# A change to a kernel

A Trainium2 kernel in raw Bass. Each change is traced through the code before it is run; then its result is given, and at the end why.

## The inputs

From the reference program:

~~~python
kernel_name = 'mk_prb_d1_jaxref_r4_495c89'
~~~

The reference program's inputs, by name, type and shape:

~~~text
L0_attn_x: float32 [4, 1024, 512]
L0_attn_log_decay: float32 [16]
L0_attn_Wq: float32 [512, 512]
L0_attn_Wk: float32 [512, 512]
L0_attn_Wv: float32 [512, 512]
L0_attn_Wo: float32 [512, 512]
L0_attn_Wg1: float32 [512, 32]
L0_attn_Wg2: float32 [32, 512]
L0_attn_norm_w: float32 [512]
L0_ffn_Wg: float32 [512, 8]
L0_ffn_w1: float32 [8, 512, 2048]
L0_ffn_w2: float32 [8, 2048, 512]
~~~

## The kernel

This version passes the check below. Parts that the changes do not touch are left out, as marked.

~~~python
from contextlib import ExitStack
import concourse.bass as bass
import numpy as np
from concourse import mybir
F32 = mybir.dt.float32
F32R = mybir.dt.float32r
BF16 = mybir.dt.bfloat16
I32 = mybir.dt.int32
U32 = mybir.dt.uint32
ALU = mybir.AluOpType
ACT = mybir.ActivationFunctionType
AX = mybir.AxisListType
P = 128
BATCH, SEQ, D = 4, 1024, 512
TOKENS = BATCH * SEQ
TILES = TOKENS // P
CHUNKS = SEQ // P
DT = D // P
HEADS, HD = 16, 32
HPG = P // HD
# ... lines 21 to 25 left out
WSET = ("q", "k", "v", "o")
EPS = 1e-5
EXPERTS, TOP, FF = 8, 2, 2048
CAP = -(-5 * TOKENS * TOP // (4 * EXPERTS))
SLOT_TILES = CAP // P
FT = FF // P
FPC = 4
FCHUNKS = FT // FPC
QUADS = P // 32
BLOCKS = [4, 1, 1, 4]
LAST = len(BLOCKS) - 1
SPARES = LAST - 1
# ... lines 38 to 43 stand in the diff
PAD_ROWS = max(BLOCKS) * P
DROPPED = 2 * EXPERTS * CAP
UNITS = 8
UNITS_PER_EXPERT = 2 * FT
WEIGHT_UNITS = 4 * DT
def build(nc, x, log_decay, wq, wk, wv, wo, wg1, wg2, norm_w, w_route, w1, w2, out):
    assert sum(BLOCKS) * P == CAP and CAP % P == 0 and set(BLOCKS[1:LAST]) == {1}
    xn_dram = nc.dram_tensor("xn_rows", (TOKENS, D), F32, kind="Internal").ap()
# ... lines 52 to 58 left out
    with ExitStack() as ctx:
        attention_only, experts_only = ExitStack(), ExitStack()
        def sb(name, shape, dt=F32, where=ctx):
            return where.enter_context(nc.sbuf_tensor(name, shape, dt))
        def sem(name):
            return ctx.enter_context(nc.semaphore(name))
        ident = sb("ident", [P, P])
        xg = sb("gathered", [P, 2, D])
        slot_rec = sb("slot_rec", [P, SLOT_TILES, REC])
# ... lines 68 to 77 stand in the diff
        w_hi, w_lo = {}, {}
        for n in "vqk":
            w_hi[n], w_lo[n] = (asb(f"w{n}_{part}", [P, DT, D], F32R) for part in ("hi", "lo"))
        xnT_hi = asb("xnT_hi", [P, DT, GT], F32R)
        xnT_lo = asb("xnT_lo", [P, DT, GT], F32R)
        small_parts = asb("small_parts", [P, DT, 2 * (HD + EXPERTS)], F32R)
        GATE_HI, GATE_LO = slice(0, HD), slice(HD, 2 * HD)
        LOG_HI, LOG_LO = slice(2 * HD, 2 * HD + EXPERTS), slice(2 * HD + EXPERTS, 2 * (HD + EXPERTS))
        LOG_BOTH = slice(LOG_HI.start, LOG_LO.stop)
# ... lines 87 to 97 left out
        before = asb("before", [P, P], BF16)
# ... lines 99 to 113 left out
        update = asb("update", [P, TPG, P])
# ... lines 115 to 130 left out
        taken = asb("taken", [P, EXPERTS])
# ... lines 132 to 134 left out
        over = asb("over", [P, TPG, TOP])
# ... lines 136 to 157 left out
        def esb(name, shape, dt=F32):
            return sb(name, shape, dt, experts_only)
        w1_hi, w1_lo, w2_hi, w2_lo = ([None] * FCHUNKS for _ in range(4))
        def ffn_chunk(c):
            for name, parts in (("w1_hi", w1_hi), ("w1_lo", w1_lo), ("w2_hi", w2_hi), ("w2_lo", w2_lo)):
                parts[c] = esb(f"{name}{c}", [P, FPC, D], F32R)
# ... lines 164 to 169 stand in the diff
            ffn_chunk(c)
        h_hi = [esb(f"h_hi{i}", [P, max(BLOCKS) * P], F32R) for i in range(2)]
        h_lo = [esb(f"h_lo{i}", [P, max(BLOCKS) * P], F32R) for i in range(2)]
        raw = esb("raw_weights", [P, UNITS, D])
        y = esb("y", [P, max(BLOCKS), D])
        x_blocks = esb("x_blocks", [P, D])
        experts_only.close()
        banks = [ctx.enter_context(nc.psum_tensor(f"bank{i}", [P, D], F32)) for i in range(8)]
        proj, sc, o_bank, t_bank = banks[0:2], banks[2:6], banks[6], banks[7]
        y_bank, xt_bank, h_bank = [banks[0], banks[1], banks[6], banks[7]], banks[2:4], banks[4:6]
# ... lines 180 to 182 left out
        LOGITS, COUNTS = slice(0, TPG * 2 * EXPERTS), slice(TPG * 2 * EXPERTS, (3 * TPG + 1) * EXPERTS)
        names = """decays_loaded decay_cols_made small_loaded norm_col_halved consts_made tables_made tables_masked decay_made carry_zero diff_ready
# ... lines 185 to 190 left out
            logits_copied logits_turned logits_read takes_ready counted counts_read slots_ready routed
            attn_w_hi attn_w_lo small_hi small_lo
            table_init pads_init dve_step
            rec_loaded spare_known first_rows_ready gather_rows_ready add_rows_ready exp_ready
# ... lines 195 to 201 stand in the diff
        xn_stored = [sem(f"xn_stored{i}") for i in range(TPG)]
        y_stored = [sem(f"y_stored{i}") for i in range(2)]
        attn_raw_loaded = [sem(f"attn_raw_loaded{i}") for i in range(UNITS)]
        raw_loaded = [sem(f"raw_loaded{i}") for i in range(UNITS)]
        first_gathered = [sem(f"first_gathered{i}") for i in range(BLOCKS[0])]
        x_gathered = [sem(f"x_gathered{i}") for i in range(2)]
        y_added = [sem(f"y_added{i}") for i in range(max(BLOCKS))]
        block = ctx.enter_context(nc.Block(no_gpsimd_drain=True))
        def wait(eng, *pairs):
            for s, v in pairs:
                if v > 0:
                    eng.wait_ge(S[s] if isinstance(s, str) else s, v)
        def spares_of(eng, e):
            wait(eng, ("spare_known", 1))
            return [eng.value_load(spare_used[0:1, i, e:e + 1], min_val=0, max_val=1) for i in range(SPARES)]
        def expert_blocks(eng, e, main, spare, skipped, used=None):
            used = used or spares_of(eng, e)
            main(0)
            for i in range(SPARES):
# ... lines 221 to 228 stand in the diff
                tiles = [(i, nj) for nj in range(1, LAST + 1) for i in range(BLOCKS[nj])]
                return dict(zip(range(5, FT, 2), tiles))
            if j == LAST and follows:
                return dict(zip(range(6, FT, 3), [(i, 0) for i in range(BLOCKS[0])]))
            return {}
        def main_added(counts, e, j):
            return (counts[0] + counts[LAST]) * e + (counts[0] if j else 0)
        HELD = 4
        def held(e, j, f):
            return e == EXPERTS - 1 and j == LAST and f >= FT - HELD
        def h_parts(e, j, f):
            if held(e, j, f) and f >= FT - 2:
                return w1_hi[0][:, f % 2, :], w1_lo[0][:, f % 2, :]
            return h_hi[f % 2], h_lo[f % 2]
        def main_count(e, j):
# ... lines 244 to 250 stand in the diff
            if j == LAST and follows and 5 <= f < 13:
                return [(1, f - 5)]
            return []
        def unit_parts(u):
            c, i = u // 8, u % 8
            hi, lo = (w1_hi, w1_lo) if i < FPC else (w2_hi, w2_lo)
            return hi[c][:, i % FPC, :], lo[c][:, i % FPC, :]
        def unit_source(e, u):
# ... lines 259 to 261 left out
            first = (c * FPC + i % FPC) * P
# ... lines 263 to 282 left out
        def token_cols(xT, i):
            return xT[:, :, i * P:(i + 1) * P].rearrange("p t (q c) -> p t q c", q=QUADS)
        def by_k_tile(blocks):
            return blocks[:, :].rearrange("p (q t c) -> p t q c", q=QUADS, t=DT)
        @block.sync
        def _(sp):
# ... lines 289 to 330 left out
            for u in range(ATTN_UNITS):
# ... lines 332 to 337 left out
                if u == ATTN_UNITS - GROUPS:
# ... lines 339 to 345 left out
                    sp.dma_start(slot_rec[:, spare_cols, :], spare_slots[0]).then_inc(S["rec_loaded"], 16)
# ... lines 347 to 368 left out
            for e in range(EXPERTS):
                for u in range(UNITS if e else 2 * UNITS, UNITS_PER_EXPERT):
                    load_unit(e, u)
                if e < EXPERTS - 1:
                    for u in range(UNITS):
                        load_unit(e + 1, u)
                    sp.wait_ge(S["add_rows_ready"], e + 1)
                    sp.wait_ge(S["exp_ready"], e + 1)
                    sp.dma_start(slot_rec[:, main_cols, :], main_slots[e + 1]).then_inc(S["rec_loaded"], 16)
                    sp.dma_start(slot_rec[:, spare_cols, :], spare_slots[e + 1]).then_inc(S["rec_loaded"], 16)
# ... lines 379 to 385 stand in the diff
            made = [0]
            def const(instruction):
                made[0] += 1
                instruction.then_inc(S["consts_made"], 1)
                pool.wait_ge(S["consts_made"], made[0])
            const(g_.iota(cols_past[:, :], pattern=[[1, P]], base=1, channel_multiplier=0,
                          allow_small_or_imprecise_dtypes=True))
            const(g_.iota(cols_left[:, :], pattern=[[-1, P]], base=P - 1, channel_multiplier=0,
# ... lines 394 to 398 left out
            const(g_.affine_select(out=ident[:, :], in_=ident[:, :], compare_op=ALU.not_equal, fill=1.0,
                                   base=0, pattern=[[-1, P]], channel_multiplier=1))
# ... lines 401 to 410 left out
            const(g_.affine_select(out=before[:, :], in_=ones_f[:, :], compare_op=ALU.is_gt, fill=0.0,
                                   base=0, pattern=[[1, P]], channel_multiplier=-1))
            blocks = same_head[:, :].rearrange("p (h e) -> p h e", e=HD)
            const(g_.affine_select(out=blocks, in_=ones_f[:, :].rearrange("p (h e) -> p h e", e=HD),
                                   compare_op=ALU.is_ge, fill=0.0, base=0, pattern=[[-HD, HPG], [0, HD]],
                                   channel_multiplier=1))
            const(g_.affine_select(out=blocks, in_=blocks, compare_op=ALU.is_ge, fill=0.0, base=HD - 1,
                                   pattern=[[HD, HPG], [0, HD]], channel_multiplier=-1))
# ... lines 419 to 422 left out
            def decayed_k(u):
                pool.wait_ge(S["k_ready"], u + 1)
                pool.wait_ge(S["decay_made"], 1)
                wait(pool, ("kd_turned", u))
                n = carried_chunks(u)
                g_.tensor_tensor(by_chunk(kdT[:, :])[:, 0:n, :], by_chunk(kT[:, :])[:, 0:n, :],
                                 k_decay[:, u % GROUPS, :].unsqueeze(1).to_broadcast([P, n, P]), ALU.mult).then_inc(S["kdT_ready"], 1)
            def decayed_q(u):
                pool.wait_ge(S["q_ready"], u + 1)
                pool.wait_ge(S["decay_made"], 1)
                wait(pool, ("attended", u))
                g_.tensor_tensor(by_chunk(qdT[:, :]), by_chunk(qT[:, :]), decay_cols(q_decay[:, u % GROUPS, :]),
                                 ALU.mult).then_inc(S["qd_ready"], 1)
            def mask_tables(first, behind):
                pool.wait_ge(S["tables_made"], behind)
                g_.affine_select(out=intra_decay[:, first:behind, :], in_=intra_decay[:, first:behind, :],
                                 compare_op=ALU.is_ge, fill=0.0, base=0, pattern=[[0, behind - first], [1, P]],
                                 channel_multiplier=-1).then_inc(S["tables_masked"], 1)
            pool.wait_ge(S["attn_w_hi"], UNITS + DT)
            const(g_.memset(slot_rec[:, :, :], 0.0))
            for j, n in enumerate(BLOCKS):
                const(g_.iota(slot_rec[:, COLUMN[j]:COLUMN[j] + n, 0:1].rearrange("p j o -> p (j o)"),
                              pattern=[[P, n]], base=TOKENS, channel_multiplier=1,
                              allow_small_or_imprecise_dtypes=True))
            unused = slot_rec[:, :, :].rearrange("p j r -> p (j r)")
            parts = [(0, by_expert[:, 0:MAIN, :].rearrange("e (p j) r -> p e (j r)", p=P))]
            for i in range(SPARES):
                rows = slice(MAIN + i * P, MAIN + (i + 1) * P)
                parts.append((COLUMN[1 + i] * REC, by_expert[:, rows, :].rearrange("e p r -> p e r")))
            for first, slots in parts:
                values = unused[:, first:first + slots.shape[2]]
                pool.dma_start(slots, values.unsqueeze(1).to_broadcast([P, EXPERTS, slots.shape[2]])
# ... lines 455 to 473 left out
            def first_gathers():
# ... lines 475 to 477 left out
                for i in range(BLOCKS[0]):
                    pool.indirect_dma_start(y[:, i, :], None, xn_dram[:, :],
                                            bass.IndirectOffsetOnAxis(ap=first_row[:, i:i + 1], axis=0),
                                            bounds_check=TOKENS - 1, oob_is_err=False).then_inc(first_gathered[i], 16)
# ... lines 482 to 507 left out
            def gather(e, j, only=None):
                for i in range(BLOCKS[j]) if only is None else only:
                    nth, col = FIRST[j] + i, COLUMN[j] + i
                    if e > 0 or nth >= BLOCKS[0] + 2:
                        wait(pool, ("x_turned", SLOT_TILES * e + nth - 1))
                    for q in range(QUADS):
                        pool.indirect_dma_start(xg[:, nth % 2, q * P:(q + 1) * P], None, xn_pieces,
# ... lines 515 to 532 stand in the diff
            for s in y_stored:
                pool.wait_ge(s, 16 * TILES // 2)
            pool.wait_ge(S["pads_init"], 16)
            pool.wait_ge(S["gather_rows_ready"], 1)
            for e in range(EXPERTS):
                for j in range(1, LAST + 1):
                    gather(e, j)
                pool.wait_ge(S["add_rows_ready"], e + 1)
                for j in range(LAST):
# ... lines 542 to 554 left out
        def _(act):
# ... lines 556 to 561 left out
            a.activation(chunk_decay[:, :], ld_col[:, :], ACT.Exp, scale=float(P)).then_inc(S["decay_made"], 1)
# ... lines 563 to 571 left out
            def weights_high(n, ts=range(DT)):
                if n == "o":
                    act.wait_ge(S["norm_col_halved"], 1)
                for t in ts:
                    u = WSET.index(n) * DT + t
                    act.wait_ge(attn_raw_loaded[u % UNITS], 16 * (u // UNITS + 1))
                    scale = norm_col[:, t:t + 1] if n == "o" else 1.0
# ... lines 579 to 597 left out
            def split_high(e, u):
# ... lines 599 to 607 left out
                a.copy(unit_parts(u)[0], raw[:, u % UNITS, :]).then_inc(S["ffn_hi"], 1)
            def oT_high(u):
                act.wait_ge(S["normed_ready"], u + 1)
                act.wait_ge(S["attn_w_lo"], WEIGHT_UNITS)
                wait(act, ("out_projected", TPG * (u // GROUPS)))
                a.copy(oT_hi[:, u % GROUPS, :], normed[:, :]).then_inc(S["oT_hi_made"], 1)
# ... lines 614 to 621 left out
            a.copy(small_parts[:, :, GATE_HI], small_raw[:, :, 0:HD]).then_inc(S["small_hi"], 1)
            a.copy(small_parts[:, :, LOG_HI], small_raw[:, :, HD:]).then_inc(S["small_hi"], 1)
            decay_tables(range(2 * HPG))
            weights_high("v")
            a.copy(g2_hi[:, :], g2_raw[:, :]).then_inc(S["small_hi"], 1)
# ... lines 627 to 634 left out
            silu_v(TPG - 1)
            def first_high(i):
                act.wait_ge(S["x_turned"], i + 1)
                a.copy(xT_hi[0][:, :, i * P:(i + 1) * P],
# ... lines 639 to 645 stand in the diff
                a.copy(kd[:, 0:n, :], by_chunk(t_bank[:, :])[:, 0:n, :]).then_inc(S["kd_ready"], 1)
            copy_kd(0)
            for u in range(ATTN_UNITS):
                g, i = u // GROUPS, u % GROUPS
                act.wait_ge(S["gate_projected"], u + 1)
                wait(act, ("gated_ready", u))
                a.activation(tanh_g[:, :], gate_bank(u)[:, :], ACT.Tanh, scale=0.5).then_inc(S["tanh_ready"], 1)
# ... lines 653 to 680 left out
            oT_high(ATTN_UNITS - 2)
            first_high(3)
            oT_high(ATTN_UNITS - 1)
            def expert(e, follows):
# ... lines 685 to 695 stand in the diff
                        act.wait_ge(S["h_done"], main_count(e, j) + f + 1)
                        a.activation(h_parts(e, j, f)[0][:, 0:n * P], h_bank[f % 2][:, 0:n * P], ACT.Relu).then_inc(S["h_hi_ready"], 1)
                        if f in turn:
                            i, nj = turn[f]
                            turned_high(SLOT_TILES * e + SLOT_TILES * (nj == 0) + FIRST[nj] + i, nj, i)
                        for de, u in split_units(j, f, follows):
                            split_high(e + de, u)
                        if j == 0 and f == 9:
                            act.wait_ge(S["rec_loaded"], 32 * (e + 1))
# ... lines 705 to 720 stand in the diff
        def _(dve):
            v_ = nc.vector
            steps = [0]
            def step(instruction):
# ... lines 725 to 727 left out
            def norm_pair(pair):
                j = pair % 2 * 2
                for i in (j, j + 1):
                    dve.wait_ge(x_in_loaded[i], 16 * (pair // 2 + 1))
                    last = v_.bn_stats(stats[:, i, :], x_in[:, i, :])
# ... lines 733 to 735 left out
                v_.tensor_scalar(var_eps[:, j:j + 2], moments[:, j:j + 2, 1], EPS, None, ALU.add).then_inc(S["var_ready"], 1)
            def normalise(t):
                j = t % TPG
                dve.wait_ge(S["rstd_ready"], t // 2 + 1)
                wait(dve, (xn_stored[j], 16 * (t // TPG)), ("xn_turned", t - TPG + 1))
                v_.tensor_scalar(xn[:, j, :], x_in[:, j, :], moments[:, j, 0:1], rstd[:, j:j + 1],
                                 ALU.subtract, ALU.mult).then_inc(S["xn_ready"], 1)
            def xnT_low(t):
# ... lines 744 to 746 left out
                v_.tensor_tensor(xnT_lo[:, :, cols], turned_xn(t), xnT_hi[:, :, cols].bitcast(F32), ALU.subtract).then_inc(S["xnT_lo_made"], 1)
# ... lines 748 to 777 left out
            def choose(g):
# ... lines 779 to 781 left out
                for t in range(TPG):
                    last = v_.max(ranked[:, t, :], logits[:, t, :])
# ... lines 784 to 789 left out
                for t in range(TPG):
                    last = v_.max_index(rank_no[:, t, :], ranked[:, t, :], logits[:, t, :])
# ... lines 792 to 811 left out
            def states(u):
# ... lines 813 to 820 left out
                if g % 2 == 0:
                    step(v_.scalar_tensor_tensor(state[:, 2, :], update[:, 0, :], decay, update[:, 1, :], ALU.mult, ALU.add))
                    step(v_.scalar_tensor_tensor(state[:, 3, :], state[:, 2, :], decay, update[:, 2, :], ALU.mult, ALU.add))
                    last = v_.scalar_tensor_tensor(carry[:, i, :], state[:, 3, :], decay, update[:, 3, :], ALU.mult, ALU.add)
                else:
                    step(v_.scalar_tensor_tensor(state[:, 1, :], carry[:, i, :], decay, update[:, 0, :], ALU.mult, ALU.add))
                    step(v_.scalar_tensor_tensor(state[:, 2, :], state[:, 1, :], decay, update[:, 1, :], ALU.mult, ALU.add))
                    last = v_.scalar_tensor_tensor(state[:, 3, :], state[:, 2, :], decay, update[:, 2, :], ALU.mult, ALU.add)
# ... lines 829 to 843 left out
            def oT_low(u):
                dve.wait_ge(S["oT_hi_made"], u + 1)
                v_.tensor_tensor(oT_lo[:, u % GROUPS, :], normed[:, :], oT_hi[:, u % GROUPS, :].bitcast(F32),
                                 ALU.subtract).then_inc(S["oT_lo_made"], 1)
            def add_residual(t, bank):
                wait(dve, ("out_projected", t + 1), (x_res_loaded[t % TPG], 16 * (t // TPG + 1)),
                     (y_stored[t % 2], 16 * (t // 2)), ("pads_init", 16))
                v_.tensor_tensor(y_attn[:, t % 2, :], bank[:, :], x_res[:, t % TPG, :], ALU.add).then_inc(S["y_ready"], 1)
            def split_low(e, u):
                dve.wait_ge(S["ffn_hi"], UNITS_PER_EXPERT * e + u + 1)
                hi, lo = unit_parts(u)
                v_.tensor_tensor(lo, raw[:, u % UNITS, :], hi.bitcast(F32), ALU.subtract).then_inc(S["ffn_lo"], 1)
# ... lines 856 to 859 left out
            def first_low(i):
                dve.wait_ge(S["xT_hi_made"], i + 1)
                part = slice(i * P, (i + 1) * P)
                v_.tensor_tensor(xT_lo[0][:, :, part], first_bank[i][:, :].rearrange("p (t c) -> p t c", t=DT),
                                 xT_hi[0][:, :, part].bitcast(F32), ALU.subtract).then_inc(S["xT_lo_made"], 1)
            def gather_rows(e):
                dve.wait_ge(S["rec_loaded"], 32 * (e + 1))
                step(v_.tensor_scalar(gather_base[:, :], slot_rec[:, :, 0], float(TOKENS - 1), float(QUADS), ALU.min, ALU.mult))
                for q in range(QUADS):
                    for i in range(QUADS):
                        last = v_.tensor_scalar(gather_row[q * 32:(q + 1) * 32, :, i], gather_base[i * 32:(i + 1) * 32, :],
                                                float(q), None, ALU.add)
                last.then_inc(S["gather_rows_ready"], 1)
            def turn_gathered(m, j, i):
                slot = (FIRST[j] + i) % 2
                uses = m // SLOT_TILES * (SLOT_TILES // 2) + (FIRST[j] + i) // 2 + 1 - BLOCKS[0] // 2
                dve.wait_ge(x_gathered[slot], 16 * QUADS * uses)
                wait(dve, ("xT_lo_made", m))
                v_.transpose(x_blocks[:, :], xg[:, slot, :]).then_inc(S["x_turned"], 1)
# ... lines 879 to 886 stand in the diff
            dve.wait_ge(S["decays_loaded"], 16)
            for h in range(HPG):
                rows = slice(h * HD, (h + 1) * HD)
                heads = ld_row[rows, :].rearrange("p (g h) -> p h g", h=HPG)
# ... lines 891 to 903 left out
            v_.tensor_tensor(small_parts[:, :, GATE_LO], small_raw[:, :, 0:HD], small_parts[:, :, GATE_HI].bitcast(F32),
                             ALU.subtract).then_inc(S["small_lo"], 1)
            v_.tensor_tensor(small_parts[:, :, LOG_LO], small_raw[:, :, HD:], small_parts[:, :, LOG_HI].bitcast(F32),
                             ALU.subtract).then_inc(S["small_lo"], 1)
# ... lines 908 to 918 left out
            v_.tensor_scalar(norm_col[:, :], norm_col[:, :], 0.5, None, ALU.mult).then_inc(S["norm_col_halved"], 1)
# ... lines 920 to 927 left out
            for u in range(ATTN_UNITS):
# ... lines 929 to 957 left out
                if i == 1 and g > 0:
# ... lines 959 to 972 left out
                    else:
                        first_used = spares_of(dve, 0)
                if i == GROUPS - 1 and g < SUPERS - 1:
                    read_logits(g + 1)
                    choose(g + 1)
                    if g < SUPERS - 2:
                        norm_pair(2 * (g + 2))
                    read_counts(g + 1)
# ... lines 981 to 987 stand in the diff
            scale_heads(ATTN_UNITS - 2)
            turn_back(ATTN_UNITS - 2)
            mean_square(ATTN_UNITS - 1)
            oT_low(ATTN_UNITS - 2)
            for i in range(1, BLOCKS[0] - 1):
                first_low(i)
            split_low(0, FPC)
            split_low(0, FPC + 1)
            first_low(BLOCKS[0] - 1)
# ... lines 997 to 1001 left out
            def add_last_residuals(js):
                for j in js:
                    wait(dve, ("out_projected", TILES - TPG + j + 1), (x_res_loaded[j], 16 * SUPERS))
                    v_.tensor_tensor(x_res[:, j, :], last_out_bank[j][:, :], x_res[:, j, :], ALU.add).then_inc(S["y_ready"], 1)
            def expert(e, follows):
                def main(j):
                    n, turn = BLOCKS[j], turns(j, follows)
                    for f in range(FT):
# ... lines 1010 to 1013 left out
                        v_.scalar_tensor_tensor(lo[:, 0:n * P], h_bank[f % 2][:, 0:n * P], 0.0,
                                                hi[:, 0:n * P].bitcast(F32), ALU.max, ALU.subtract).then_inc(S["h_lo_ready"], 1)
                        if e == j == f == 0:
                            add_last_residuals(LAST_Y[3:])
                        if f in turn:
                            i, nj = turn[f]
                            turn_gathered(SLOT_TILES * e + SLOT_TILES * (nj == 0) + FIRST[nj] + i, nj, i)
                            turned_low(SLOT_TILES * e + SLOT_TILES * (nj == 0) + FIRST[nj] + i, nj, i)
# ... lines 1022 to 1024 left out
                            gather_rows(0)
                        if j == 0 and f == 10:
                            dve.wait_ge(S["exp_ready"], e + 1)
                            wait(dve, ("adds_over", len(BLOCKS) * e))
# ... lines 1029 to 1035 stand in the diff
                    for i in range(1, n, 2):
                        col = COLUMN[j] + i
# ... lines 1038 to 1049 stand in the diff
        def _(pe):
            mm = nc.tensor.matmul
            def product(dest, left, right, k_tiles=1, at=lambda ap, t: ap, at_r=None, between=lambda i: None):
                at_r = at_r or at
                passes = [(0, 0), (0, 1), (1, 0)]
                n = k_tiles * len(passes)
                i = 0
                for t in range(k_tiles):
                    for l, r in passes:
                        last = mm(dest, at(left[l], t), at_r(right[r], t), start=(i == 0), stop=(i == n - 1))
                        i += 1
                        between(i)
                return last
            def turn(dest, source, tiles):
                for t in range(tiles):
                    last = nc.tensor.transpose(dest[:, t * P:(t + 1) * P], source[:, t * P:(t + 1) * P], ident[:, :])
                return last
            slab = lambda ap, t: ap[:, t, :]
            xnT, oT = (xnT_hi, xnT_lo), (oT_hi, oT_lo)
            def project(n, u, bank, done, between=lambda i: None):
                cols = slice(u % GROUPS * P, (u % GROUPS + 1) * P)
                product(bank[:, :], (w_hi[n], w_lo[n]), xnT, DT, lambda ap, t: ap[:, t, cols], slab,
                        between).then_inc(S[done], 1)
# ... lines 1073 to 1076 left out
            def project_small(g):
                for t in range(DT):
                    for part in xnT:
                        last = mm(small_bank(g)[0:LOG_BOTH.stop, :], small_parts[:, t, :], part[:, t, :],
                                  start=(t == 0 and part is xnT_hi), stop=(t == DT - 1 and part is xnT_lo))
                last.then_inc(S["small_projected"], 1)
            def weights_arrive(n):
                first = WSET.index(n) * DT
# ... lines 1085 to 1091 left out
            def score(u):
# ... lines 1093 to 1097 left out
                for c in range(TPG):
                    part = slice(c * P, (c + 1) * P)
                    for r in range(HPG):
                        rows = slice(r * HD, (r + 1) * HD)
                        last = mm(sc[r][:, part], kT[rows, part], qT[rows, part], start=True, stop=True)
                last.then_inc(S["scored"], 1)
            def turn_logits(g):
# ... lines 1105 to 1107 left out
                for j in range(TPG):
                    first = LOGITS.start + j * 2 * EXPERTS
                    last = nc.tensor.transpose(t_bank[:, first:first + 2 * EXPERTS], logitsT[LOG_BOTH, j * P:(j + 1) * P],
                                               ident[LOG_BOTH, LOG_BOTH])
                last.then_inc(S["logits_turned"], 1)
            def count(g):
                pe.wait_ge(S["takes_ready"], g + 1)
                wait(pe, ("gated_ready", GROUPS * g))
                first = COUNTS.start
                mm(o_bank[:, first:first + TPG * EXPERTS], before[:, :], takes[:, :, :].rearrange("p t e -> p (t e)"),
                   start=True, stop=False, skip_group_check=True)
                for j in range(TPG):
                    part = slice(first + (j + 1) * EXPERTS, first + (TPG + 1) * EXPERTS)
                    last = mm(o_bank[:, part].rearrange("p (t e) -> p t e", e=EXPERTS), ones[:, :],
# ... lines 1122 to 1304 left out
            def expert(e, follows):
# ... lines 1306 to 1309 left out
                def main(j):
# ... lines 1311 to 1319 left out
                    def down_part(f, i):
                        part, c = slice(i * P, (i + 1) * P), f // FPC
                        hi, lo = h_parts(e, j, f)
                        for l, (hx, wx) in enumerate(((hi, w2_hi), (hi, w2_lo), (lo, w2_hi))):
                            last = mm(y_bank[i][:, :], hx[:, part], wx[c][:, f % FPC, :],
                                      start=(f == 0 and l == 0), stop=(f == FT - 1 and l == 2))
                        if f == FT - 1:
                            last.then_inc(S["y_done"], 1)
                    def down(f):
# ... lines 1329 to 1331 left out
                        if j == 0 and f % FPC == 0:
                            pe.wait_ge(S["ffn_lo"], UNITS_PER_EXPERT * e + 8 * (f // FPC + 1))
# ... lines 1334 to 1340 left out
                    wait(pe, ("xT_lo_made", SLOT_TILES * e + FIRST[j] + n))
# ... lines 1342 to 1346 left out
                            pe.wait_ge(S["h_lo_ready"], main_count(e, j) + f)
                        elif f > 0:
                            down(f - 1)
                    if held(e, j, FT - 1):
# ... lines 1351 to 1377 stand in the diff
        "L0_attn_Wg2", "L0_attn_norm_w", "L0_ffn_Wg", "L0_ffn_w1", "L0_ffn_w2"]
def kernel(**inputs):
    import concourse.bacc as _bacc
    from concourse import mybir as _mybir
# ... lines 1382 to 1384 left out
    for name in _INS:
        a = np.ascontiguousarray(inputs[name])
        arrays[f"in_{name}"] = a
        args.append(nc.dram_tensor(f"in_{name}", a.shape, _mybir.dt.from_np(a.dtype), kind="ExternalInput").ap())
    args.append(nc.dram_tensor("out_rows", (TOKENS + PAD_ROWS, D), F32, kind="ExternalOutput").ap())
# ... lines 1390 to 1392 left out
~~~

## The check

Each version is built for the chip and then run in the instruction-level simulator with its race detector on. The run must end, and the outputs must be finite and agree with the reference within bounds. A version can fail by a data race, a semaphore race, a deadlock, NaN or inf, wrong values, a read of memory that it has not written, or a refusal by the build. The simulator fills memory that was never written with NaN and refuses most reads of bytes that still belong to an earlier tile. The race detector takes semaphore waits and drains, with what follows from them, as order. Queue order serves between TensorE's matmuls and transposes, except in the row-tile case below; on another engine it does not order a compute instruction's write after an earlier compute instruction's read, whatever the distance. It also counts as data races, when nothing orders them, two engines on one PSUM bank and 32-partition quadrant, reads included; two matmuls from different row tiles of one tiling mode into one bank and quadrant; and two Pool instructions in which different Q7 cores both read or both write the same 16 partitions, the cores being counted from each operand's start partition. A wait on an engine's compute instruction covers its earlier compute instructions. Most reads of SBUF or PSUM bytes last written under another tensor's name are refused, padding included.

## Change 1, to the kernel above

~~~diff
--- before.py
+++ after.py
@@ -38,6 +38,9 @@
 MAIN = (BLOCKS[0] + BLOCKS[LAST]) * P
 FIRST = [sum(BLOCKS[:j]) for j in range(len(BLOCKS))]
 COLUMN = [0, MAIN // P, MAIN // P + 1, BLOCKS[0]]
+HALF = P // 2
+PIECES = {1: FCHUNKS, 2: 2 * FCHUNKS}
+Y_SLOTS = [[0, 1, 2, 3], [0], [0, 1], [0, 1, 2, 3]]
 BY_ACT = [(n + 1) // 2 for n in BLOCKS]
 BY_DVE = [n // 2 for n in BLOCKS]
 REC = 2 + EXPERTS
@@ -68,10 +71,11 @@
         gather_base = sb("gather_base", [P, SLOT_TILES])
         first_row = sb("first_row", [P, BLOCKS[0]], I32)
         gather_row = sb("gather_row", [P, SLOT_TILES, QUADS], I32)
-        add_row = sb("add_row", [P, SLOT_TILES], I32)
+        add_row = sb("add_row", [P, SLOT_TILES + 1], I32)
         slot_exp = sb("slot_exp", [P, SLOT_TILES, REC - 1])
         slot_sum = sb("slot_sum", [P, SLOT_TILES])
-        slot_gate = sb("slot_gate", [P, SLOT_TILES])
+        gates = sb("gates", [P, SLOT_TILES + 1])
+        slot_gate, swapped_gate = gates[:, 0:SLOT_TILES], gates[:, SLOT_TILES:]
         spare_used = sb("spare_used", [1, SPARES, EXPERTS], I32)
         def asb(name, shape, dt=F32):
             return sb(name, shape, dt, attention_only)
@@ -164,6 +168,11 @@
         ffn_chunk(0)
         xT_hi, xT_lo = [], []
         for j, n in enumerate(BLOCKS):
+            if j == 1:
+                x_halves = esb("x_halves", [P, 2, DT, 2 * HALF], F32R)
+                xT_hi.append(None)
+                xT_lo.append(None)
+                continue
             xT_hi.append(esb(f"xT_hi{j}", [P, DT, n * P], F32R))
             xT_lo.append(esb(f"xT_lo{j}", [P, DT, n * P], F32R))
         for c in range(1, FCHUNKS):
@@ -195,7 +204,8 @@
             x_turned xT_hi_made xT_lo_made h_done h_hi_ready h_lo_ready adds_over
             ffn_hi ffn_lo y_done y_by_act y_by_dve""".split()
         names += [f"{n}{j}" for j in range(1, LAST) for n in ("spare_h_done", "spare_h_ready", "spare_turned",
-                  "spare_hi_made", "spare_lo_made", "spare_y_done", "spare_y_by_act")]
+                  "spare_h_summed", "spare_hi_made", "spare_lo_made", "spare_y_done", "spare_far_out", "spare_y_summed")]
+        names.append("spare_tile_out")
         S = {n: sem(n) for n in names}
         x_in_loaded = [sem(f"x_in_loaded{i}") for i in range(TPG)]
         x_res_loaded = [sem(f"x_res_loaded{i}") for i in range(TPG)]
@@ -221,8 +231,8 @@
                 with eng.If(used[i] > 0):
                     spare(1 + i)
                 with eng.Else():
-                    for name, count in skipped:
-                        eng.sem_inc(S[f"{name}{1 + i}"], count)
+                    for name, count in skipped(1 + i):
+                        eng.sem_inc(S[name], count)
             main(LAST)
         def turns(j, follows):
             if j == 0:
@@ -244,7 +254,19 @@
             return 2 * FT * e + (FT if j else 0)
         def evicted(e, j):
             done = [("y_by_act", main_added(BY_ACT, e, j)), ("y_by_dve", main_added(BY_DVE, e, j))]
-            return done + [(f"spare_y_by_act{k}", e + (0 < k < j)) for k in range(1, LAST)]
+            return done + [(f"spare_y_summed{k}", e + (k < j)) for k in range(1, LAST)] + [("spare_tile_out", e + (j == LAST))]
+        near, far = slice(0, HALF), slice(HALF, P)
+        def half_gates(j):
+            first = slot_gate[:, COLUMN[1]:COLUMN[1] + 1]
+            return (first[near, :], swapped_gate[far, :]) if j == 1 else (swapped_gate[near, :], first[far, :])
+        def half_cols(h, part):
+            return x_halves[:, h, :, part * HALF:(part + 1) * HALF].rearrange("p t (q c) -> p t q c", q=QUADS // 2)
+        def half_blocks(h):
+            return by_k_tile(x_blocks)[:, :, h * QUADS // 2:(h + 1) * QUADS // 2, :]
+        def by_part(ap):
+            return ap.rearrange("p (f part s) -> p f part s", f=FPC, part=2)
+        def h_sum(c):
+            return x_blocks[:, c % 2 * FPC * HALF:(c % 2 + 1) * FPC * HALF].rearrange("p (f s) -> p f s", f=FPC)
         def split_units(j, f, follows):
             if j == 0 and f < 8:
                 return [(0, 8 + 3 * f + i) for i in range(3)]
@@ -379,7 +401,7 @@
             for s in y_stored:
                 sp.wait_ge(s, 16 * TILES // 2)
             for i, s in enumerate(y_added):
-                sp.wait_ge(s, 16 * EXPERTS * sum(n > i for n in BLOCKS))
+                sp.wait_ge(s, 16 * EXPERTS * sum(i in slots for slots in Y_SLOTS))
         @block.gpsimd
         def _(pool):
             g_ = nc.gpsimd
@@ -515,18 +537,26 @@
                                                 bass.IndirectOffsetOnAxis(ap=gather_row[:, col, q:q + 1], axis=0),
                                                 bounds_check=QUADS * TOKENS - 1, oob_is_err=False).then_inc(x_gathered[nth % 2], 16)
             def scatter(e, j):
+                if 0 < j < LAST:
+                    col = COLUMN[1] if j == 1 else SLOT_TILES
+                    pool.wait_ge(S[f"spare_y_summed{j}"], e + 1)
+                    pool.indirect_dma_start(out[:, :], bass.IndirectOffsetOnAxis(ap=add_row[near, col:col + 1], axis=0),
+                                            y[near, 0, :], None, compute_op=ALU.add).then_inc(y_added[0], 16)
+                    if j == 2:
+                        col = COLUMN[2]
+                        pool.wait_ge(S["spare_tile_out"], e + 1)
+                        pool.indirect_dma_start(out[:, :], bass.IndirectOffsetOnAxis(ap=add_row[:, col:col + 1], axis=0),
+                                                y[:, 1, :], None, compute_op=ALU.add).then_inc(y_added[1], 16)
+                    return
                 for i in range(BLOCKS[j]):
-                    if 0 < j < LAST:
-                        pool.wait_ge(S[f"spare_y_by_act{j}"], e + 1)
-                    else:
-                        written = main_added(BY_DVE if i % 2 else BY_ACT, e, j) + i // 2 + 1
-                        wait(pool, ("y_by_dve" if i % 2 else "y_by_act", written))
+                    written = main_added(BY_DVE if i % 2 else BY_ACT, e, j) + i // 2 + 1
+                    wait(pool, ("y_by_dve" if i % 2 else "y_by_act", written))
                     col = COLUMN[j] + i
                     pool.indirect_dma_start(out[:, :], bass.IndirectOffsetOnAxis(ap=add_row[:, col:col + 1], axis=0),
                                             y[:, i, :], None, compute_op=ALU.add).then_inc(y_added[i], 16)
             def confirm(e, j):
-                for i in range(BLOCKS[j]):
-                    uses = [sum(n > i for n in BLOCKS[:k]) for k in (j + 1, len(BLOCKS))]
+                for i in Y_SLOTS[j]:
+                    uses = [sum(i in slots for slots in Y_SLOTS[:k]) for k in (j + 1, len(BLOCKS))]
                     wait(pool, (y_added[i], 16 * uses[1] * e + 16 * uses[0]))
                 pool.sem_inc(S["adds_over"], 1)
             head_scales(ATTN_UNITS - 1)
@@ -639,7 +669,11 @@
                        first_bank[i][:, :].rearrange("p (t c) -> p t c", t=DT)).then_inc(S["xT_hi_made"], 1)
             def turned_high(m, j, i):
                 act.wait_ge(S["x_turned"], m + 1)
-                a.copy(token_cols(xT_hi[j], i), by_k_tile(x_blocks)).then_inc(S["xT_hi_made"], 1)
+                if j == 1:
+                    a.copy(half_cols(0, 0), half_blocks(0))
+                    a.copy(half_cols(1, 0), half_blocks(1)).then_inc(S["xT_hi_made"], 1)
+                else:
+                    a.copy(token_cols(xT_hi[j], i), by_k_tile(x_blocks)).then_inc(S["xT_hi_made"], 1)
             def copy_kd(u):
                 act.wait_ge(S["kd_turned"], u + 1)
                 n = carried_chunks(u)
@@ -685,11 +719,10 @@
                 def rows_out(j):
                     for i in range(0, BLOCKS[j], 2):
                         col = COLUMN[j] + i
-                        done = (f"spare_y_done{j}", e + 1) if 0 < j < LAST else ("y_done", main_added(BLOCKS, e, j) + i + 1)
                         act.wait_ge(S["add_rows_ready"], e + 1)
-                        wait(act, done, ("adds_over", len(BLOCKS) * e + j))
+                        wait(act, ("y_done", main_added(BLOCKS, e, j) + i + 1), ("adds_over", len(BLOCKS) * e + j))
                         a.activation(y[:, i, :], y_bank[i][:, :], ACT.Copy, scale=slot_gate[:, col:col + 1]
-                                     ).then_inc(S[f"spare_y_by_act{j}" if 0 < j < LAST else "y_by_act"], 1)
+                                     ).then_inc(S["y_by_act"], 1)
                 def main(j):
                     n, turn = BLOCKS[j], turns(j, follows)
                     for f in range(FT):
@@ -705,16 +738,39 @@
                             wait(act, ("add_rows_ready", e))
                             a.activation(slot_exp[:, :, :], slot_rec[:, :, 1:], ACT.Exp).then_inc(S["exp_ready"], 1)
                     rows_out(j)
-                def spare(j):
+                def half_spare(j):
+                    first = PIECES[j] * e
                     for c in range(FCHUNKS + 1):
                         if c < FCHUNKS:
-                            act.wait_ge(S[f"spare_h_done{j}"], FCHUNKS * e + c + 1)
-                            a.activation(xg[:, c % 2, :], h_bank[c % 2][:, :], ACT.Relu).then_inc(S[f"spare_h_ready{j}"], 1)
+                            act.wait_ge(S[f"spare_h_done{j}"], first + c + 1)
+                            a.copy(xg[:, c % 2, :], h_bank[c % 2][:, :]).then_inc(S[f"spare_h_ready{j}"], 1)
                         if c > 0:
-                            wait(act, (f"spare_turned{j}", FCHUNKS * e + c))
-                            a.copy(h_hi[(c - 1) % 2][:, :], xt_bank[(c - 1) % 2][:, :]).then_inc(S[f"spare_hi_made{j}"], 1)
-                    rows_out(j)
-                expert_blocks(act, e, main, spare, (("spare_h_ready", FCHUNKS), ("spare_hi_made", FCHUNKS), ("spare_y_by_act", 1)))
+                            wait(act, (f"spare_h_summed{j}", FCHUNKS * e + c))
+                            a.activation(by_part(h_hi[(c - 1) % 2][:, :])[:, :, 0, :], h_sum(c - 1), ACT.Relu
+                                         ).then_inc(S[f"spare_hi_made{j}"], 1)
+                    act.wait_ge(S["add_rows_ready"], e + 1)
+                    wait(act, (f"spare_y_done{j}", j * e + 1), ("adds_over", len(BLOCKS) * e + j))
+                    a.activation(y[near, 2, :], y_bank[0][far, :], ACT.Copy, scale=half_gates(j)[1]).then_inc(S[f"spare_far_out{j}"], 1)
+                def whole_spare():
+                    first = PIECES[2] * e + FCHUNKS
+                    for c in range(FCHUNKS + 1):
+                        if c < FCHUNKS:
+                            act.wait_ge(S["spare_h_done2"], first + c + 1)
+                            a.activation(xg[:, c % 2, :], h_bank[c % 2][:, :], ACT.Relu).then_inc(S["spare_h_ready2"], 1)
+                        if c > 0:
+                            wait(act, ("spare_turned2", first + c))
+                            a.copy(h_hi[(c - 1) % 2][:, :], xt_bank[(c - 1) % 2][:, :]).then_inc(S["spare_hi_made2"], 1)
+                    act.wait_ge(S["spare_y_done2"], 2 * e + 2)
+                    col = COLUMN[2]
+                    a.activation(y[:, 1, :], y_bank[1][:, :], ACT.Copy, scale=slot_gate[:, col:col + 1]).then_inc(S["spare_tile_out"], 1)
+                def spare(j):
+                    half_spare(j)
+                    if j == 2:
+                        whole_spare()
+                def skipped(j):
+                    signals = [(f"spare_h_ready{j}", PIECES[j]), (f"spare_hi_made{j}", PIECES[j]), (f"spare_far_out{j}", 1)]
+                    return signals + [("spare_tile_out", 1)] * (j == 2)
+                expert_blocks(act, e, main, spare, skipped)
             for e in range(EXPERTS):
                 expert(e, e < EXPERTS - 1)
         @block.vector
@@ -879,8 +935,13 @@
                 dve.wait_ge(S["x_turned"], m + 1)
             def turned_low(m, j, i):
                 dve.wait_ge(S["xT_hi_made"], m + 1)
-                v_.tensor_tensor(token_cols(xT_lo[j], i), by_k_tile(x_blocks), token_cols(xT_hi[j], i).bitcast(F32),
-                                 ALU.subtract).then_inc(S["xT_lo_made"], 1)
+                if j == 1:
+                    v_.tensor_tensor(half_cols(0, 1), half_blocks(0), half_cols(0, 0).bitcast(F32), ALU.subtract)
+                    v_.tensor_tensor(half_cols(1, 1), half_blocks(1), half_cols(1, 0).bitcast(F32),
+                                     ALU.subtract).then_inc(S["xT_lo_made"], 1)
+                else:
+                    v_.tensor_tensor(token_cols(xT_lo[j], i), by_k_tile(x_blocks), token_cols(xT_hi[j], i).bitcast(F32),
+                                     ALU.subtract).then_inc(S["xT_lo_made"], 1)
             dve.wait_ge(S["consts_made"], 3)
             v_.tensor_scalar(diff[:, :], diff[:, :], 0.0, None, ALU.max).then_inc(S["diff_ready"], 1)
             v_.memset(taken[:, :], 0.0).then_inc(S["carry_zero"], 1)
@@ -981,7 +1042,7 @@
                     give_slots(g + 1)
                     if g == SUPERS - 2:
                         v_.tensor_scalar(spare_used[:, 0, :], taken[0:1, :], float(MAIN), None, ALU.is_gt)
-                        v_.tensor_scalar(spare_used[:, 1, :], taken[0:1, :], float(MAIN + P), None, ALU.is_gt).then_inc(S["spare_known"], 1)
+                        v_.tensor_scalar(spare_used[:, 1, :], taken[0:1, :], float(MAIN + HALF), None, ALU.is_gt).then_inc(S["spare_known"], 1)
                     else:
                         normalise(TPG * (g + 2))
                         normalise(TPG * (g + 2) + 1)
@@ -1029,7 +1090,10 @@
                             step(v_.tensor_reduce(slot_sum[:, :], slot_exp[:, :, 1:], AX.X, ALU.add))
                             step(v_.reciprocal(slot_sum[:, :], slot_sum[:, :]))
                             step(v_.tensor_tensor(slot_gate[:, :], slot_sum[:, :], slot_exp[:, :, 0], ALU.mult))
-                            v_.tensor_copy(add_row[:, :], slot_rec[:, :, 0]).then_inc(S["add_rows_ready"], 1)
+                            v_.tensor_copy(swapped_gate[far, :], slot_gate[near, COLUMN[1]:COLUMN[1] + 1])
+                            v_.tensor_copy(swapped_gate[near, :], slot_gate[far, COLUMN[1]:COLUMN[1] + 1])
+                            v_.tensor_copy(add_row[near, SLOT_TILES:], slot_rec[far, COLUMN[1], 0:1])
+                            v_.tensor_copy(add_row[:, 0:SLOT_TILES], slot_rec[:, :, 0]).then_inc(S["add_rows_ready"], 1)
                         if j == LAST and f == 0 and follows:
                             wait(dve, *[(s, 16 * QUADS * (SLOT_TILES // 2 * (e + 1) - BLOCKS[0] // 2)) for s in x_gathered])
                             gather_rows(e + 1)
@@ -1038,12 +1102,32 @@
                         dve.wait_ge(S["y_done"], main_added(BLOCKS, e, j) + i + 1)
                         wait(dve, ("adds_over", len(BLOCKS) * e + j))
                         v_.tensor_scalar(y[:, i, :], y_bank[i][:, :], slot_gate[:, col:col + 1], None, ALU.mult).then_inc(S["y_by_dve"], 1)
+                def half_spare(j):
+                    first = PIECES[j] * e
+                    for c in range(FCHUNKS):
+                        h_both, turned = by_part(h_hi[c % 2][:, :]), by_part(xt_bank[c % 2][:, :])
+                        dve.wait_ge(S[f"spare_turned{j}"], first + c + 1)
+                        v_.tensor_reduce(h_sum(c), turned.rearrange("p f part s -> p f s part"), AX.X, ALU.add
+                                         ).then_inc(S[f"spare_h_summed{j}"], 1)
+                        dve.wait_ge(S[f"spare_hi_made{j}"], first + c + 1)
+                        v_.scalar_tensor_tensor(h_both[:, :, 1, :], h_sum(c), 0.0, h_both[:, :, 0, :].bitcast(F32),
+                                                ALU.max, ALU.subtract).then_inc(S[f"spare_lo_made{j}"], 1)
+                    dve.wait_ge(S[f"spare_far_out{j}"], e + 1)
+                    v_.scalar_tensor_tensor(y[near, 0, :], y_bank[0][near, :], half_gates(j)[0],
+                                            y[near, 2, :], ALU.mult, ALU.add).then_inc(S[f"spare_y_summed{j}"], 1)
+                def whole_spare():
+                    first = PIECES[2] * e + FCHUNKS
+                    for c in range(FCHUNKS):
+                        dve.wait_ge(S["spare_hi_made2"], first + c + 1)
+                        v_.tensor_tensor(h_lo[c % 2][:, :], xt_bank[c % 2][:, :], h_hi[c % 2][:, :].bitcast(F32),
+                                         ALU.subtract).then_inc(S["spare_lo_made2"], 1)
                 def spare(j):
-                    for c in range(FCHUNKS):
-                        dve.wait_ge(S[f"spare_hi_made{j}"], FCHUNKS * e + c + 1)
-                        v_.tensor_tensor(h_lo[c % 2][:, :], xt_bank[c % 2][:, :], h_hi[c % 2][:, :].bitcast(F32),
-                                         ALU.subtract).then_inc(S[f"spare_lo_made{j}"], 1)
-                expert_blocks(dve, e, main, spare, (("spare_lo_made", FCHUNKS),), None if e else first_used)
+                    half_spare(j)
+                    if j == 2:
+                        whole_spare()
+                def skipped(j):
+                    return [(f"spare_h_summed{j}", FCHUNKS), (f"spare_lo_made{j}", PIECES[j]), (f"spare_y_summed{j}", 1)]
+                expert_blocks(dve, e, main, spare, skipped, None if e else first_used)
             for e in range(EXPERTS):
                 expert(e, e < EXPERTS - 1)
         @block.tensor
@@ -1351,27 +1435,54 @@
                         down_tile_by_tile(range(FT - HELD, FT))
                     else:
                         down(FT - 1)
-                def spare(j):
+                def half_spare(j):
+                    first = PIECES[j] * e
                     pe.wait_ge(S["xT_lo_made"], SLOT_TILES * (e + 1))
                     for c in range(FCHUNKS + 2):
                         if c < FCHUNKS:
-                            product(h_bank[c % 2][:, :], (xT_hi[j], xT_lo[j]), (w1_hi[c], w1_lo[c]), DT,
-                                    slab).then_inc(S[f"spare_h_done{j}"], 1)
+                            for t in range(DT):
+                                for w in (w1_hi, w1_lo):
+                                    last = mm(h_bank[c % 2][:, :], x_halves[:, j - 1, t, :], w[c][:, t, :],
+                                              start=(t == 0 and w is w1_hi), stop=(t == DT - 1 and w is w1_lo))
+                            last.then_inc(S[f"spare_h_done{j}"], 1)
                         if 0 < c <= FCHUNKS:
-                            wait(pe, (f"spare_h_ready{j}", FCHUNKS * e + c))
+                            wait(pe, (f"spare_h_ready{j}", first + c))
                             turn(xt_bank[(c - 1) % 2], xg[:, (c - 1) % 2, :], FPC).then_inc(S[f"spare_turned{j}"], 1)
                         if c > 1:
-                            wait(pe, (f"spare_lo_made{j}", FCHUNKS * e + c - 1))
+                            wait(pe, (f"spare_lo_made{j}", first + c - 1))
                             if c == 2:
                                 banks_read(j)
                             d = c - 2
                             for f in range(FPC):
+                                for w in (w2_hi, w2_lo):
+                                    last = mm(y_bank[0][:, :], h_hi[d % 2][:, f * P:(f + 1) * P], w[d][:, f, :],
+                                              start=(d == f == 0 and w is w2_hi), stop=(d == FCHUNKS - 1 and f == FPC - 1 and w is w2_lo))
+                    last.then_inc(S[f"spare_y_done{j}"], 1)
+                def whole_spare():
+                    first = PIECES[2] * e + FCHUNKS
+                    for c in range(FCHUNKS + 2):
+                        if c < FCHUNKS:
+                            product(h_bank[c % 2][:, :], (xT_hi[2], xT_lo[2]), (w1_hi[c], w1_lo[c]), DT,
+                                    slab).then_inc(S["spare_h_done2"], 1)
+                        if 0 < c <= FCHUNKS:
+                            wait(pe, ("spare_h_ready2", first + c))
+                            turn(xt_bank[(c - 1) % 2], xg[:, (c - 1) % 2, :], FPC).then_inc(S["spare_turned2"], 1)
+                        if c > 1:
+                            wait(pe, ("spare_lo_made2", first + c - 1))
+                            d = c - 2
+                            for f in range(FPC):
                                 part = slice(f * P, (f + 1) * P)
                                 for l, (hx, wx) in enumerate(((h_hi, w2_hi), (h_hi, w2_lo), (h_lo, w2_hi))):
-                                    last = mm(y_bank[0][:, :], hx[d % 2][:, part], wx[d][:, f, :],
+                                    last = mm(y_bank[1][:, :], hx[d % 2][:, part], wx[d][:, f, :],
                                               start=(d == f == l == 0), stop=(d == FCHUNKS - 1 and f == FPC - 1 and l == 2))
-                    last.then_inc(S[f"spare_y_done{j}"], 1)
-                expert_blocks(pe, e, main, spare, (("spare_h_done", FCHUNKS), ("spare_turned", FCHUNKS), ("spare_y_done", 1)))
+                    last.then_inc(S["spare_y_done2"], 1)
+                def spare(j):
+                    half_spare(j)
+                    if j == 2:
+                        whole_spare()
+                def skipped(j):
+                    return [(f"spare_h_done{j}", PIECES[j]), (f"spare_turned{j}", PIECES[j]), (f"spare_y_done{j}", j)]
+                expert_blocks(pe, e, main, spare, skipped)
             for e in range(EXPERTS):
                 expert(e, e < EXPERTS - 1)
 _INS = ["L0_attn_x", "L0_attn_log_decay", "L0_attn_Wq", "L0_attn_Wk", "L0_attn_Wv", "L0_attn_Wo", "L0_attn_Wg1",
~~~

### Trace

1. The diff in order.
 - Constants: `HALF` = 64, `PIECES` = {1: 4, 2: 8}, `Y_SLOTS`.
 - `add_row` gains column 10. `gates` holds `slot_gate` and `swapped_gate`.
 - `x_halves` replaces the two `xT_*1` tensors.
 - Semaphores: `spare_h_summed`, `spare_far_out` and `spare_y_summed` per spare, plus `spare_tile_out`.
 - `skipped` becomes a function, and `evicted` waits on the new names.
 - Helpers view `x_blocks` and `x_halves` by halves.
 - The tail wait and `confirm` use `Y_SLOTS`, and `scatter` gets a branch for the spares.
 - Scalar: half copies, `half_spare`, `whole_spare`. Vector: two-part lows, threshold `MAIN + HALF`, swapped gate and row, reduce and sum. Tensor: packed hi/lo matmuls.

2. Space. Two tensors of 4·128·4 = 2048 bytes leave and `x_halves` adds 2·4·128·4 = 4096 bytes, so that swap is even. `gates` and `add_row` add a few bytes.

3. Values of a half tile. The stationary `x_halves[:, j - 1, t, :]` holds 64 hi columns and 64 lo columns. `h_bank` rows 0–63 therefore hold x_hi·(w_hi+w_lo) and rows 64–127 hold x_lo·(w_hi+w_lo). After the turn, `"p f part s -> p f s part"` adds the two, which is the full product before Relu. Part 0 of `h_hi` gets Relu, and part 1 gets max(sum,0) minus part 0. The down product again leaves hi rows near and lo rows far, and the last step adds them. `half_blocks(h)` takes quads 2h and 2h+1, giving [P,4,2,32], as `half_cols` does. The arithmetic holds.

4. Gates. For j=1 the near gate is `first[near]` and the far one `swapped_gate[far]`, copied from `slot_gate[near]`. For j=2 they are `swapped_gate[near]` (from far) and `first[far]`. The copies follow `step(...slot_gate...)`. `add_rows_ready` sits on the last copy and covers the earlier ones. Overwriting them for the next expert follows `("adds_over", len(BLOCKS) * e)`. `y_bank[0][near]`, its gate and `y[near, 2]` all start at partition 0, so the operands are legal.

5. Can `h_sum(c)` overwrite `x_blocks` while it is still read? On the first trip the Vector engine waits `spare_turned`, which the Tensor engine signals after `pe.wait_ge(S["xT_lo_made"], SLOT_TILES * (e + 1))`, so every earlier turned tile has been consumed. For piece 2 over piece 0, the Tensor engine turns piece 2 in iteration 3, after iteration 2's wait `spare_lo_made, first + 1`. That covers the Vector engine's own read, and `spare_hi_made` covers the Scalar engine's.

6. `h_hi` is rewritten for piece 2 after `spare_h_summed`, which follows turn 2 in iteration 3, after down 0 in iteration 2. `xg[:, 0]` for piece 2 is written after piece 0 was summed, hence turned. `h_bank[0]` for piece 2 follows iteration 1's `spare_h_ready` of first+1. `xt_bank[0]` for piece 2 follows the same `spare_lo_made` wait. The last iteration waits first+4, so spare 2 and the whole tile start with both banks drained. The whole tile's counters start at 8e+4, which matches `PIECES[2]`.

7. Counts. `spare_y_done2` rises by 2 per expert; its waits are 2e+1 and 2e+2, and the skip adds j = 2. `spare_h_summed2` rises by 4, and its skip adds `FCHUNKS`. `y_added` for slots 0–3 takes 4, 3, 2, 2 DMAs per expert, which is what `Y_SLOTS` gives the tail and `confirm`. No deadlock appears.

8. The `y` slots. `y[near, 2]` is written after `adds_over` 4e+j, so block 0's slot 2 is out. For j=2 that also implies `spare_y_summed1`. `y[:, 1]` was last scattered in block 0 and is confirmed. `evicted` protects `y_bank[0]` and `y_bank[1]` through `spare_y_summed` and `spare_tile_out`; the body of `banks_read` is left out.

9. Scatter destinations, by rows of `out`. Unused slots hold pad rows from `pattern=[[P, n]], base=TOKENS, channel_multiplier=1`, run once per block. A four-tile block gets TOKENS+0..511, each tile its own 128 rows. Each one-tile spare gets TOKENS+0..127, so columns 8 and 9 hold the same pad rows. Scattering is unconditional: a skipped spare still signals, and its scatter adds into pads.

10. Formerly one block's scatters named distinct pads, and each spare issued one DMA. Now `scatter(e, 2)` issues two. The first uses `add_row[near, 10]`, copied from `slot_rec[far, COLUMN[1], 0:1]`, whose pads are TOKENS+64..127. The second uses `add_row[:, 9]`, whose pads are TOKENS+0..127. Do these meet? With `taken` at or below 1024+64, all 64 far slots and all 128 slots of column 9 are pads, so rows TOKENS+64..127 are named by both. Up to 1151 some still coincide.

11. Does a line order them? Between the two stands only `pool.wait_ge(S["spare_tile_out"], e + 1)`. That counts the Scalar engine's eviction or, on a skip, an immediate `sem_inc`. Nothing waits `y_added[0]` between the first DMA and the second; `confirm(e, 2)` comes after both. The Trainium skill's DMA page says two DMAs on one queue are not ordered, and that an accumulate reads its destination and writes it later, with only the earlier DMA's semaphore as protection. Two read-modify-writes of the same DRAM rows can therefore be in flight together.

12. Would it be harmless? The pad rows carry no result, so the numbers need not change. The bytes still have two unordered writers, which is a DRAM data race. With 8192 choices over 8 experts the mean is 1024 per expert, so an expert at or below 1088 always exists and the overlap is met whatever the input. Whether the detector resolves indirect rows is not shown, though the four distinct pad tiles of a main block fit such a reading.

13. Forecast: the new compute chains are ordered and the sums come out right. The one open place is the pair of accumulating scatters in `scatter(e, 2)`, which share pad rows TOKENS+64..127 with no `y_added` wait between. A data race is the likeliest first failure. If the detector does not see those rows, the version would pass.

Verdict before the run: it fails with a data race (chance of passing: 36 in 100).

### Result

The version failed with a data race.

~~~text
RaceCondition: Single-core race (core 0)
READ(out_rows) without proper synchronization with prior op WRITE(out_rows) that updates y_added0 to 48, but this READ only waited on y_added0 >= 32. Both are SDMA packets (numbered per (queue, engine) ring, over the whole run, in the order their producers registered them): prior is packet #101 on SWDGE queue 0 (qPoolDynamic) engine 0; current is packet #102 on SWDGE queue 0 (qPoolDynamic) engine 8: different SDMA engines of one queue, and nothing but a waited semaphore orders packets across engines. Remedy: wait the earlier DMA's semaphore before issuing the later one, or keep every packet of [cut]
Prior Instruction I-1749 :  PL DMACopy out=[dt.float32@out_rows_set:[[512, 4608], [1, 512]]] in=[dt.float32@y_set:[[2048, 64], [1, 512]], dt.int32@add_row_set+10:[[11, 64], [1, 1]], R[Pool_last_index_1747]] queue=qPoolDynamic mode=Copy oob_is_err=True cce_op=AluOpType.add single_packet=False ant_dge_precooked=False  update:S[y_added0]+=16
Current Instruction I-1753 :  PL DMACopy out=[dt.float32@out_rows_set:[[512, 4608], [1, 512]]] in=[dt.float32@y_set+512:[[2048, 128], [1, 512]], dt.int32@add_row_set+9:[[11, 128], [1, 1]], R[Pool_last_index_1751]] queue=qPoolDynamic mode=Copy oob_is_err=True cce_op=AluOpType.add single_packet=False ant_dge_precooked=False  update:S[y_added1]+=16
~~~

## Trying a fix

Steps 10 and 11 found this fault. The message's `y_added0` to 48 is the `add_row_set+10` scatter of `scatter(0, 2)`; the current DMA reads `add_row_set+9`, with only 32, block 1's total, waited. A repair can wait for 48 before the second scatter. The message's remedy is cut.

~~~diff
--- before.py
+++ after.py
@@ -546,4 +546,5 @@
                         col = COLUMN[2]
                         pool.wait_ge(S["spare_tile_out"], e + 1)
+                        pool.wait_ge(y_added[0], 16 * (len(BLOCKS) * e + j + 1))
                         pool.indirect_dma_start(out[:, :], bass.IndirectOffsetOnAxis(ap=add_row[:, col:col + 1], axis=0),
                                                 y[:, 1, :], None, compute_op=ALU.add).then_inc(y_added[1], 16)
~~~

Slot 0 is scattered once in each of four blocks, so the wait asks for 48 at expert 0 and 64 more per later expert, exactly the first DMA's full count. That DMA is already issued and depends on nothing later, so no deadlock arises. Both `y_added` counts and `confirm` stay unchanged. The remaining risk is a fault hidden behind this first race, in the half-tile chains or left-out lines; the trace found those chains ordered, which favours a pass. Chance of passing: 85 in 100.

The patched version passed the check.

The run confirms that the wait on `y_added[0]` removes the reported race and that no further fault shows in the simulator; the patched version was not run on a chip. It cures the fault, since the second scatter is issued only after the first has landed. It gives up the overlap of these two DMAs, also for an expert whose rows would be disjoint. Disjoint pad rows, set where the `iota` fills `slot_rec`, would be another place. The 32 in the cause is the total through block 1; block 1 itself adds 16.

## Why change 1 failed

The deciding rule is in the message and in the Trainium skill's DMA page: sharing one queue does not order two such DMAs, and an accumulate can lose a write that lands in between. Before the change each spare issued a single scatter, and the four of a main block name distinct rows, so no pair with a shared row existed inside one `scatter`. A chip can lose adds too, but only in pad rows; those probably never reach the result, though the lines that return it are left out.

The trace in hindsight. Steps 9 to 11 decided it. Step 7's count of `y_added` gives the value that the added wait needs. The result answers the doubt of step 12 in favour of a detector that resolves indirect rows: the scatters of a main block have no completion wait between them, name distinct pads and pass. At least two claims lean on left-out lines: `banks_read` in step 8, and in step 12 that pad rows carry no result.

To carry over. When a change splits one accumulating scatter into two with no completion wait between them, list every destination row of both, padding rows included, and check that the sets are disjoint; where they are not, make them disjoint or let the second wait for the first one's full count.
